# A change to a kernel

A Trainium2 kernel in Tile for eight cores. Each change is traced through the code before it is run; then its result is given, and at the end why.

## The reference

~~~python
import numpy as np
import jax
import jax.numpy as jnp
def _softmax(x, axis=-1):
    return jax.nn.softmax(x, axis=axis)
def _gelu(x):
    return jax.nn.gelu(x, approximate=True)
def _silu(x):
    return jax.nn.silu(x)
def _sigmoid(x):
    return jax.nn.sigmoid(x)
def _layernorm(x, axis=-1, eps=1e-05):
    m = jnp.mean(x, axis=axis, keepdims=True)
    v = jnp.var(x, axis=axis, keepdims=True)
    return (x - m) / jnp.sqrt(v + eps)
def _scatter_add(tgt, idx, src, axis=0):
    return tgt.at[idx].add(src)
def _segment_sum(src, seg, n):
    return jax.ops.segment_sum(src, seg, n)
kernel_name = 'mk_cond_resid_d1_seqx_r2_7f8ea8'
def setup_float32(seed: int=0):
    np.random.seed(seed)
    _w = jnp.asarray
    def _rec_inputs():
        import jax
        import jax.numpy as jnp
        _rk = jax.random.key(0)
        x = -5.722e-05 + 0.9998 * jax.random.normal(jax.random.fold_in(_rk, 1), (2, 2048, 512), jnp.float32)
        _lenS = 2048 - jax.random.randint(jax.random.fold_in(_rk, 7), (2,), 0, max(1, 2048 // 4) + 1, jnp.int32)
        _lenS2 = 2048 - jax.random.randint(jax.random.fold_in(_rk, 8), (2,), 0, max(1, 2048 // 4) + 1, jnp.int32)
        cond_1024 = -0.0142567 + 1.00875 * jax.random.normal(jax.random.fold_in(_rk, 11), (2, 512), jnp.float32)
        return (x, cond_1024)
    x, cond_1024 = _rec_inputs()
    def _L0_cond_setup():
        import jax, jax.numpy as jnp
        import numpy as np
        MODEL_DIM = 512
        NUM_HEADS = 16
        HEAD_DIM = MODEL_DIM // NUM_HEADS
        BATCH = 16
        KEY_LEN = 2048
        key = jax.random.key(0)
        ks = jax.random.split(key, 10)
        u = lambda k, shape: jax.random.uniform(k, shape, jnp.float32, -0.5, 0.5)
        return {'hidden_states': jax.random.normal(ks[0], (BATCH, 1, MODEL_DIM), jnp.float32), 'key_value_states': jax.random.normal(ks[1], (BATCH, KEY_LEN, MODEL_DIM), jnp.float32), 'Wq': u(ks[2], (MODEL_DIM, MODEL_DIM)), 'bq': u(ks[3], (MODEL_DIM,)), 'Wk': u(ks[4], (MODEL_DIM, MODEL_DIM)), 'bk': u(ks[5], (MODEL_DIM,)), 'Wv': u(ks[6], (MODEL_DIM, MODEL_DIM)), 'bv': u(ks[7], (MODEL_DIM,)), 'Wo': u(ks[8], (MODEL_DIM, MODEL_DIM)), 'bo': u(ks[9], (MODEL_DIM,))}
    _L0_cond_all = _L0_cond_setup()
    _L0_cond_in = {k: v for k, v in _L0_cond_all.items() if k in ('Wq', 'bq', 'Wk', 'bk', 'Wv', 'bv', 'Wo', 'bo')}
    del _L0_cond_all
    return {'x': x, 'cond_1024': cond_1024, 'L0_cond_Wq': _L0_cond_in['Wq'], 'L0_cond_bq': _L0_cond_in['bq'], 'L0_cond_Wk': _L0_cond_in['Wk'], 'L0_cond_bk': _L0_cond_in['bk'], 'L0_cond_Wv': _L0_cond_in['Wv'], 'L0_cond_bv': _L0_cond_in['bv'], 'L0_cond_Wo': _L0_cond_in['Wo'], 'L0_cond_bo': _L0_cond_in['bo']}
def reference_float32(x, cond_1024, L0_cond_Wq, L0_cond_bq, L0_cond_Wk, L0_cond_bk, L0_cond_Wv, L0_cond_bv, L0_cond_Wo, L0_cond_bo):
    import jax
    import jax.numpy as jnp
    def _L0_cond_ref(hidden_states, key_value_states, Wq, bq, Wk, bk, Wv, bv, Wo, bo):
        import jax, jax.numpy as jnp
        import numpy as np
        MODEL_DIM = 512
        NUM_HEADS = 16
        HEAD_DIM = MODEL_DIM // NUM_HEADS
        BATCH = 16
        KEY_LEN = 2048
        B, K = (key_value_states.shape[0], key_value_states.shape[1])
        H, Dh = (NUM_HEADS, HEAD_DIM)
        q = hidden_states @ Wq.T + bq
        k = key_value_states @ Wk.T + bk
        v = key_value_states @ Wv.T + bv
        q = q.reshape(B, 1, H, Dh).transpose(0, 2, 1, 3)
        k = k.reshape(B, K, H, Dh).transpose(0, 2, 1, 3)
        v = v.reshape(B, K, H, Dh).transpose(0, 2, 1, 3)
        q = q / jnp.sqrt(jnp.asarray(Dh, q.dtype))
        scores = jnp.einsum('bhqd,bhkd->bhqk', q, k)[:, :, 0, :]
        attn = jnp.clip(scores, 0.0, 1.0)
        context = attn[..., None] * v
        context = context.transpose(0, 2, 1, 3).reshape(B, K, H * Dh)
        output = context @ Wo.T + bo
        return output
    x = x + _L0_cond_ref(cond_1024[:, None, :], x, L0_cond_Wq, L0_cond_bq, L0_cond_Wk, L0_cond_bk, L0_cond_Wv, L0_cond_bv, L0_cond_Wo, L0_cond_bo)
    return x
_drawn_inputs = setup_float32
def setup_float32(seed=0):
    import zlib
    import numpy as np
    out = dict(_drawn_inputs(seed))
    spreads = {}
    factors = {'L0_cond_bo': 5.945}
    for name, (base, spread) in spreads.items():
        noise = np.random.default_rng([zlib.crc32(name.encode()), seed]).standard_normal(out[name].shape)
        drawn = base * np.exp(spread * noise) if base else spread * noise
        out[name] = jnp.asarray(drawn.astype(out[name].dtype))
    for name, factor in factors.items():
        out[name] = (out[name] * factor).astype(out[name].dtype)
    return out
def setup_inputs():
    return {k: jnp.asarray(v).astype(jnp.bfloat16) for k, v in setup_float32(0).items()}
def reference(**inputs):
    out = reference_float32(**{k: v.astype(jnp.float32) for k, v in inputs.items()})
    return jax.tree.map(lambda v: v.astype(jnp.bfloat16), out)
~~~

## The kernel

This version passes the check below.

~~~python
import concourse.bass as bass
from concourse import mybir
from concourse.libnrt import (
    PhysicalAddress,
    get_dma_mask_from_physical,
    logical_to_physical_core_id,
)
BF = mybir.dt.bfloat16
F32 = mybir.dt.float32
ALU = mybir.AluOpType
ACTF = mybir.ActivationFunctionType
ENG = mybir.EngineType
PIECES = [(0, 1), (1, 2), (2, 4)]
ORDER = [
    (0, 0), (1, 0), (4, 0), (0, 1), (2, 0), (1, 1), (5, 0), (3, 0), (4, 1), (6, 0), (5, 1),
    (7, 0), (2, 1), (0, 2), (1, 2), (3, 1), (4, 2), (6, 1), (5, 2), (7, 1),
    (2, 2), (3, 2), (6, 2), (7, 2),
]
def input_shard_spec():
    q = ("core_b", "hbm")
    return {
        "x": ("core_a", q, None),
        "cond_1024": ("core_a", None),
        "L0_cond_Wq": (q, None),
        "L0_cond_bq": (q,),
        "L0_cond_Wk": (q, None),
        "L0_cond_bk": (q,),
    }
def to_rank0(arm, r=None):
    base = arm.logical - arm.logical % 8
    src = arm.pa.phys if r is None else logical_to_physical_core_id(base + r, arm.node_id_4)
    phys = logical_to_physical_core_id(base, arm.node_id_4)
    mask = get_dma_mask_from_physical(src, phys)
    pa = PhysicalAddress.from_phys(phys, node_id=arm.node_id_4)
    return pa.pnc, arm.pa.rid, mask
def kernel(tc, ins, outs):
    nc = tc.nc
    out = outs[0]
    x, cond = ins["x"], ins["cond_1024"]
    Wq, bq = ins["L0_cond_Wq"], ins["L0_cond_bq"]
    Wk, bk = ins["L0_cond_Wk"], ins["L0_cond_bk"]
    Wv, bv = ins["L0_cond_Wv"], ins["L0_cond_bv"]
    Wo, bo = ins["L0_cond_Wo"], ins["L0_cond_bo"]
    P = 128
    scale = float(1.0 / (32.0 ** 0.5))
    groups = [list(range(8))]
    ov = out.rearrange("b (s p j) o -> p (b s) j o", p=P, j=4)
    with (
        tc.sbuf_pool(name="sb", bufs=1) as sb,
        tc.psum_pool(name="pt", bufs=3) as pt,
        tc.psum_pool(name="ps", bufs=1) as ps,
        tc.psum_pool(name="pv", bufs=2) as pv,
        tc.psum_pool(name="po", bufs=2) as po,
    ):
        def tl(shape, name, dt=BF):
            return sb.tile(shape, dt, name=name)
        cond_s, wq_s, wk_s = tl([P, 512], "cond_s"), tl([P, 512], "wq_s"), tl([P, 512], "wk_s")
        bq_s, bk_s = tl([P, 1], "bq_s"), tl([P, 1], "bk_s")
        bo_s, bv_s = tl([1, 512], "bo_s"), tl([P, 4], "bv_s")
        x_s = [tl([P, 1, 512], "x_s0"), tl([P, 1, 512], "x_s1"), tl([P, 2, 512], "x_s2")]
        xr = [x_s[0][:, 0], x_s[1][:, 0], x_s[2][:, 0], x_s[2][:, 1]]
        wv_s = [tl([P, 2, 512], f"wv_s{h}") for h in range(2)]
        wo_s = [tl([P, 2, 512], "wo_s0"), tl([P, 1, 512], "wo_s2"), tl([P, 1, 512], "wo_s3")]
        wor = [wo_s[0][:, 0], wo_s[0][:, 1], wo_s[1][:, 0], wo_s[2][:, 0]]
        xv = x[0].rearrange("(p j) i -> p j i", j=4)
        wvv = Wv[:, :].rearrange("(p c) i -> p c i", c=4)
        wov = Wo[:, :].rearrange("(o p) c -> p o c", p=P)
        zz = tl([P, 512], "zz")
        ones = tl([1, P], "ones")
        warm = tl([P, 1], "warm")
        ident = tl([P, P], "ident")
        hmask, hb = tl([P, 4, 2], "hmask", F32), tl([P, 4, 2], "hb")
        a_s = tl([P, 5, 8], "a_s")
        a_all = tl([P, 8, 5, 8], "a_all")
        big = tl([P, 8, 4, 512], "big")
        nc.gpsimd.dma_start(out=bk_s[:], in_=bk[:].unsqueeze(1))
        nc.gpsimd.memset(ident[:], 1.0)
        nc.gpsimd.affine_select(
            out=ident[:], in_=ident[:], compare_op=ALU.is_equal, fill=0.0,
            base=0, pattern=[[-1, P]], channel_multiplier=1,
        )
        nc.gpsimd.dma_start(out=bv_s[:], in_=bv[:].rearrange("(p c) -> p c", c=4))
        nc.gpsimd.dma_start(out=bo_s[:], in_=bo[:].unsqueeze(0))
        with (
            tc.collective(
                replica_groups=groups, shared_outs=[a_all[:], big[:]], sems=25
            ) as cc,
            tc.manual_schedule(engines={ENG.PE, ENG.Activation, ENG.DVE}),
        ):
            s_at = cc.sems[24]
            nc.vector.memset(zz[:], 0.0)
            nc.vector.memset(ones[:], 1.0)
            nc.vector.memset(warm[:], 0.0)
            nc.vector.memset(a_s[:], 0.0)
            nc.vector.memset(hmask[:], 0.0)
            for h in range(4):
                nc.vector.memset(hmask[32 * h:32 * h + 32, h], scale)
            rb = (nc.vector.partition_id() // 4) * 4
            dyn = tl([1, 8], "dyn")
            nc.vector.memset(dyn[:], 0.0)
            nc.vector.memset(dyn[:, bass.ds(rb, 4)], 1.0)
            nc.sync.dma_start(out=cond_s[:], in_=cond[:, :].broadcast_to([P, 512]))
            nc.sync.dma_start(out=wq_s[:], in_=Wq[:, :])
            nc.sync.dma_start(out=wv_s[0][:], in_=wvv[:, 0:2])
            nc.sync.dma_start(out=wk_s[:], in_=Wk[:, :])
            nc.sync.dma_start(out=bq_s[:], in_=bq[:].unsqueeze(1))
            nc.sync.dma_start(out=x_s[0][:], in_=xv[:, 0:1])
            nc.sync.dma_start(out=wv_s[1][:], in_=wvv[:, 2:4])
            nc.sync.dma_start(out=wo_s[0][:], in_=wov[:, 0:2])
            nc.sync.dma_start(out=wo_s[1][:], in_=wov[:, 2:3])
            nc.gpsimd.tensor_mul(hb[:], hmask[:], bq_s[:].unsqueeze(2).broadcast_to([P, 4, 2]))
            nc.scalar.activation(warm[:], warm[:], ACTF.Identity)
            d = po.tile([P, 512], F32, name="d", tag="o")
            def dummy(n, w=512):
                for _ in range(n):
                    nc.tensor.matmul(d[:, 0:w], zz[:, 0:P], zz[:, 0:w], start=True, stop=True)
            def copy(eng, dst, src):
                if eng == "a":
                    nc.scalar.copy(dst, src)
                else:
                    nc.vector.tensor_copy(dst, src)
            def transposes(dst_sb, blocks, eng):
                t = pt.tile([P, 4, P], BF, name="t", tag="t")
                for k, b in enumerate(blocks):
                    nc.tensor.transpose(t[:, k], b, ident[:])
                copy(eng, dst_sb, t[:])
            wvT = [tl([P, 4, P], f"wvT{c}") for c in range(4)]
            woT = [tl([P, 4, 256], f"woT{h}") for h in range(2)]
            xT = [tl([P, 4, P], f"xT{j}") for j in range(4)]
            V = [tl([P, 4, P], f"V{j}") for j in range(4)]
            attn = [tl([P, P], f"attn{j}") for j in range(4)]
            ctx = [tl([P, 4, P], f"ctx{j}") for j in range(4)]
            ot = [tl([P, b - a, 512], f"ot{k}") for k, (a, b) in enumerate(PIECES)]
            otr = [ot[0][:, 0], ot[1][:, 0], ot[2][:, 0], ot[2][:, 1]]
            def do_xT(j, eng):
                transposes(xT[j][:], [xr[j][:, i * P:(i + 1) * P] for i in range(4)], eng)
            def do_wvT(c, eng):
                transposes(wvT[c][:], [wv_s[c // 2][:, c % 2, i * P:(i + 1) * P] for i in range(4)], eng)
            def do_woT(o, eng):
                b = wor[o].rearrange("p (c f) -> p f c", f=4)
                transposes(woT[o // 2][:, :, (o % 2) * P:(o % 2 + 1) * P], [b[:, c] for c in range(4)], eng)
            vps = {}
            def do_V(j, cs):
                if cs[0] == 0:
                    vps[j] = pv.tile([P, 4, P], F32, name="v", tag="v")
                for c in cs:
                    for i in range(4):
                        nc.tensor.matmul(vps[j][:, c], wvT[c][:, i], xT[j][:, i], start=(i == 0), stop=(i == 3))
            def ev_V(j, cs):
                for c in cs:
                    nc.scalar.activation(V[j][:, c], vps[j][:, c], ACTF.Identity, bias=bv_s[:, c:c + 1])
            arep = tl([P, 5, 4, 4, 8], "arep")
            def rep():
                src = a_all[:].bitcast(F32)[:, bass.ds(rb, 4)]
                dst = arep[:].bitcast(F32)
                nc.vector.tensor_copy(
                    dst, src.rearrange("p r i h -> p i r h").unsqueeze(4).broadcast_to([P, 5, 4, 4, 4])
                )
            def do_sc(j):
                sc = ps.tile([P, P], F32, name="sc", tag="ps")
                def lhs(i, np_):
                    return arep[0:np_, i].rearrange("p r h e -> p (r h e)")
                for i in range(4):
                    nc.tensor.matmul(sc[:], lhs(i, P), xT[j][:, i], start=(i == 0), stop=False)
                nc.tensor.matmul(sc[:], lhs(4, 1), ones[:], start=False, stop=True)
                nc.vector.tensor_scalar(attn[j][:], sc[:], 0.0, 1.0, op0=ALU.max, op1=ALU.min)
            def do_ctx(j, a=0, b=4):
                nc.vector.tensor_mul(
                    ctx[j][:, a:b], V[j][:, a:b], attn[j][:].unsqueeze(1).broadcast_to([P, b - a, P])
                )
            def do_ctx_direct(j, c):
                nc.vector.scalar_tensor_tensor(
                    out=ctx[j][:, c], in0=vps[j][:, c], scalar=bv_s[:, c:c + 1], in1=attn[j][:],
                    op0=ALU.add, op1=ALU.mult,
                )
            ops = {}
            def do_out(j, h, cs=(0, 1, 2, 3)):
                if h == 0 and cs[0] == 0:
                    ops[j] = po.tile([P, 512], F32, name="o_p", tag="o")
                o = ops[j][:, h * 256:(h + 1) * 256]
                if cs[0] == 0:
                    nc.tensor.matmul(o, ones[:], bo_s[:, h * 256:(h + 1) * 256], start=True, stop=False)
                for c in cs:
                    nc.tensor.matmul(o, ctx[j][:, c], woT[h][:, c], start=False, stop=(c == 3))
            def do_add(j, a=0, b=512):
                nc.vector.tensor_add(otr[j][:, a:b], ops[j][:, a:b], xr[j][:, a:b])
            dummy(8)
            qtmp, q, qblk = tl([P, 512], "qtmp", F32), tl([P, 1], "q", F32), tl([P, 4, 2], "qblk")
            nc.vector.scalar_tensor_tensor(
                out=qtmp[:], in0=wq_s[:], scalar=1.0, in1=cond_s[:], op0=ALU.mult, op1=ALU.mult,
                accum_out=q[:],
            )
            nc.vector.tensor_scalar(qblk[:], hmask[:], q[:], None, op0=ALU.mult)
            do_wvT(0, "a")
            a_p = ps.tile([P, 5, 8], F32, name="a_p", tag="ps")
            q8, hb8 = qblk[:].rearrange("p h e -> p (h e)"), hb[:].rearrange("p h e -> p (h e)")
            for i in range(4):
                nc.tensor.matmul(a_p[:, i], wk_s[:, i * P:(i + 1) * P], q8, start=True, stop=False)
                nc.tensor.matmul(a_p[:, i], wk_s[:, i * P:(i + 1) * P], hb8, start=False, stop=True)
            nc.tensor.matmul(a_p[0:1, 4], bk_s[:], q8, start=True, stop=False)
            nc.tensor.matmul(a_p[0:1, 4], bk_s[:], hb8, start=False, stop=True)
            nc.vector.tensor_copy(a_s[:, 0:4], a_p[:, 0:4])
            nc.vector.tensor_copy(a_s[0:1, 4], a_p[0:1, 4])
            for t in (wo_s[2], x_s[1], x_s[2]):
                nc.vector.tensor_copy(t[0:1, 0, 0:1], a_s[0:1, 4, 0:1])
            nc.sync.dma_start(out=wo_s[2][:], in_=wov[:, 3:4])
            nc.sync.dma_start(out=x_s[1][:], in_=xv[:, 1:2])
            nc.sync.dma_start(out=x_s[2][:], in_=xv[:, 2:4])
            inc = cc.remote_dma_broadcast_einops(
                a_all[:].rearrange("p r i h -> p r (i h)"), a_s[:].rearrange("p i h -> p (i h)"),
                remote_sem=s_at, repeat="R p f -> S p R f",
            )
            cc.wait_inc(s_at, inc, acquire=[a_all[:]])
            do_xT(0, "a")
            do_wvT(1, "v")
            do_wvT(2, "v")
            do_wvT(3, "a")
            do_V(0, (0, 1, 2, 3))
            ev_V(0, (0, 1, 2, 3))
            rep()
            do_woT(0, "a")
            do_sc(0)
            do_woT(1, "v")
            do_ctx(0, 0, 2)
            do_ctx(0, 2, 4)
            do_woT(2, "a")
            do_out(0, 0)
            do_add(0, 0, 256)
            do_woT(3, "v")
            do_xT(1, "a")
            do_out(0, 1)
            do_add(0, 256, 512)
            do_V(1, (0, 1, 2, 3))
            ev_V(1, (0, 1, 2, 3))
            do_sc(1)
            do_xT(2, "v")
            do_ctx(1)
            do_xT(3, "a")
            do_V(2, (0, 1))
            do_out(1, 0)
            do_out(1, 1)
            do_add(1)
            do_V(2, (2, 3))
            ev_V(2, (0, 1, 2, 3))
            do_sc(2)
            do_ctx(2)
            do_V(3, (0, 1))
            do_out(2, 0)
            do_out(2, 1)
            do_add(2)
            do_V(3, (2, 3))
            ev_V(3, (0, 1, 2, 3))
            do_sc(3)
            do_ctx(3)
            do_out(3, 0)
            do_out(3, 1)
            do_add(3)
            for arm in tc.SwitchCoreId([ENG.Pool, ENG.SP], n=512):
                r = arm.logical % 8
                if r == 0:
                    for s, k in ORDER:
                        a, b = PIECES[k]
                        if s == 0:
                            nc.sync.dma_start(out=ov[:, 0, a:b], in_=ot[k][:])
                        else:
                            n = bin(to_rank0(arm, s)[2]).count("1")
                            cc.wait_inc(cc.sems[s * 3 + k], n, acquire=[big[:, s, a:b]])
                            nc.sync.dma_start(out=ov[:, s, a:b], in_=big[:, s, a:b])
                else:
                    pnc, rid, mask = to_rank0(arm)
                    for k, (a, b) in enumerate(PIECES):
                        cc.remote_dma(
                            big[:, r, a:b], ot[k][:], remote_sem=cc.sems[r * 3 + k],
                            pid=pnc, routing_id=rid, dma_engine_mask=mask,
                        )
~~~

## The check

Each version is built for the chip and then run in the instruction-level simulator with its race detector on. The run must end, and the outputs must be finite and agree with the reference within bounds. A version can fail by a data race, a semaphore race, a deadlock, NaN or inf, wrong values, a read of memory that it has not written, or a refusal by the build. The simulator fills memory that was never written with NaN and refuses most reads of bytes that still belong to an earlier tile. Tile gives a tile its slot at its first write; tiles of one tag take their slots in the order in which the code first writes them, while other ready work may be reordered; a deadlock over slots is found when the kernel is built. The race detector takes semaphore waits and drains, with what follows from them, as order. Queue order serves between TensorE's matmuls and transposes, except in the row-tile case below; on another engine it does not order a compute instruction's write after an earlier compute instruction's read, whatever the distance. It also counts as data races, when nothing orders them, two engines on one PSUM bank and 32-partition quadrant, reads included; two matmuls from different row tiles of one tiling mode into one bank and quadrant; and two Pool instructions in which different Q7 cores both read or both write the same 16 partitions, the cores being counted from each operand's start partition. A wait on an engine's compute instruction covers its earlier compute instructions. Most reads of SBUF or PSUM bytes last written under another tensor's name are refused, padding included.

## Change 1, to the kernel above

~~~diff
--- before.py
+++ after.py
@@ -56,7 +56,7 @@
             return sb.tile(shape, dt, name=name)
         cond_s, wq_s, wk_s = tl([P, 512], "cond_s"), tl([P, 512], "wq_s"), tl([P, 512], "wk_s")
         bq_s, bk_s = tl([P, 1], "bq_s"), tl([P, 1], "bk_s")
-        bo_s, bv_s = tl([1, 512], "bo_s"), tl([P, 4], "bv_s")
+        bo_s, bv_s = tl([P, 512], "bo_s"), tl([P, 4], "bv_s")
         x_s = [tl([P, 1, 512], "x_s0"), tl([P, 1, 512], "x_s1"), tl([P, 2, 512], "x_s2")]
         xr = [x_s[0][:, 0], x_s[1][:, 0], x_s[2][:, 0], x_s[2][:, 1]]
         wv_s = [tl([P, 2, 512], f"wv_s{h}") for h in range(2)]
@@ -66,7 +66,7 @@
         wvv = Wv[:, :].rearrange("(p c) i -> p c i", c=4)
         wov = Wo[:, :].rearrange("(o p) c -> p o c", p=P)
         zz = tl([P, 512], "zz")
-        ones = tl([1, P], "ones")
+        ones = tl([P, P], "ones")
         warm = tl([P, 1], "warm")
         ident = tl([P, P], "ident")
         hmask, hb = tl([P, 4, 2], "hmask", F32), tl([P, 4, 2], "hb")
@@ -80,7 +80,7 @@
             base=0, pattern=[[-1, P]], channel_multiplier=1,
         )
         nc.gpsimd.dma_start(out=bv_s[:], in_=bv[:].rearrange("(p c) -> p c", c=4))
-        nc.gpsimd.dma_start(out=bo_s[:], in_=bo[:].unsqueeze(0))
+        nc.gpsimd.dma_start(out=bo_s[0:1, :], in_=bo[:].unsqueeze(0))
         with (
             tc.collective(
                 replica_groups=groups, shared_outs=[a_all[:], big[:]], sems=25
@@ -90,6 +90,7 @@
             s_at = cc.sems[24]
             nc.vector.memset(zz[:], 0.0)
             nc.vector.memset(ones[:], 1.0)
+            nc.vector.memset(bo_s[:], 0.0)
             nc.vector.memset(warm[:], 0.0)
             nc.vector.memset(a_s[:], 0.0)
             nc.vector.memset(hmask[:], 0.0)
@@ -140,15 +141,18 @@
                 b = wor[o].rearrange("p (c f) -> p f c", f=4)
                 transposes(woT[o // 2][:, :, (o % 2) * P:(o % 2 + 1) * P], [b[:, c] for c in range(4)], eng)
             vps = {}
-            def do_V(j, cs):
-                if cs[0] == 0:
-                    vps[j] = pv.tile([P, 4, P], F32, name="v", tag="v")
-                for c in cs:
+            def do_V(j, h):
+                vps[j, h] = pv.tile([P, 2, P], F32, name="v", tag="v")
+                for c in range(2):
                     for i in range(4):
-                        nc.tensor.matmul(vps[j][:, c], wvT[c][:, i], xT[j][:, i], start=(i == 0), stop=(i == 3))
-            def ev_V(j, cs):
-                for c in cs:
-                    nc.scalar.activation(V[j][:, c], vps[j][:, c], ACTF.Identity, bias=bv_s[:, c:c + 1])
+                        nc.tensor.matmul(
+                            vps[j, h][:, c], wvT[2 * h + c][:, i], xT[j][:, i], start=(i == 0), stop=(i == 3)
+                        )
+            def ev_V(j, h):
+                for c in (2 * h, 2 * h + 1):
+                    nc.scalar.activation(
+                        V[j][:, c], vps[j, h][:, c % 2], ACTF.Identity, bias=bv_s[:, c:c + 1]
+                    )
             arep = tl([P, 5, 4, 4, 8], "arep")
             def rep():
                 src = a_all[:].bitcast(F32)[:, bass.ds(rb, 4)]
@@ -162,16 +166,11 @@
                     return arep[0:np_, i].rearrange("p r h e -> p (r h e)")
                 for i in range(4):
                     nc.tensor.matmul(sc[:], lhs(i, P), xT[j][:, i], start=(i == 0), stop=False)
-                nc.tensor.matmul(sc[:], lhs(4, 1), ones[:], start=False, stop=True)
+                nc.tensor.matmul(sc[:], lhs(4, P), ones[:], start=False, stop=True)
                 nc.vector.tensor_scalar(attn[j][:], sc[:], 0.0, 1.0, op0=ALU.max, op1=ALU.min)
             def do_ctx(j, a=0, b=4):
                 nc.vector.tensor_mul(
                     ctx[j][:, a:b], V[j][:, a:b], attn[j][:].unsqueeze(1).broadcast_to([P, b - a, P])
-                )
-            def do_ctx_direct(j, c):
-                nc.vector.scalar_tensor_tensor(
-                    out=ctx[j][:, c], in0=vps[j][:, c], scalar=bv_s[:, c:c + 1], in1=attn[j][:],
-                    op0=ALU.add, op1=ALU.mult,
                 )
             ops = {}
             def do_out(j, h, cs=(0, 1, 2, 3)):
@@ -201,56 +200,62 @@
             nc.tensor.matmul(a_p[0:1, 4], bk_s[:], hb8, start=False, stop=True)
             nc.vector.tensor_copy(a_s[:, 0:4], a_p[:, 0:4])
             nc.vector.tensor_copy(a_s[0:1, 4], a_p[0:1, 4])
-            for t in (wo_s[2], x_s[1], x_s[2]):
-                nc.vector.tensor_copy(t[0:1, 0, 0:1], a_s[0:1, 4, 0:1])
-            nc.sync.dma_start(out=wo_s[2][:], in_=wov[:, 3:4])
-            nc.sync.dma_start(out=x_s[1][:], in_=xv[:, 1:2])
-            nc.sync.dma_start(out=x_s[2][:], in_=xv[:, 2:4])
             inc = cc.remote_dma_broadcast_einops(
                 a_all[:].rearrange("p r i h -> p r (i h)"), a_s[:].rearrange("p i h -> p (i h)"),
                 remote_sem=s_at, repeat="R p f -> S p R f",
             )
+            for t in (wo_s[2], x_s[1], x_s[2]):
+                nc.gpsimd.tensor_copy(t[0:1, 0, 0:1], a_s[0:1, 4, 0:1])
+            nc.sync.dma_start(out=wo_s[2][:], in_=wov[:, 3:4])
+            nc.sync.dma_start(out=x_s[1][:], in_=xv[:, 1:2])
+            nc.sync.dma_start(out=x_s[2][:], in_=xv[:, 2:4])
             cc.wait_inc(s_at, inc, acquire=[a_all[:]])
-            do_xT(0, "a")
-            do_wvT(1, "v")
+            do_xT(0, "v")
+            do_wvT(1, "a")
             do_wvT(2, "v")
             do_wvT(3, "a")
-            do_V(0, (0, 1, 2, 3))
-            ev_V(0, (0, 1, 2, 3))
+            do_V(0, 0)
+            ev_V(0, 0)
+            do_V(0, 1)
+            ev_V(0, 1)
             rep()
-            do_woT(0, "a")
+            do_woT(0, "v")
             do_sc(0)
-            do_woT(1, "v")
+            do_woT(1, "a")
             do_ctx(0, 0, 2)
             do_ctx(0, 2, 4)
-            do_woT(2, "a")
+            do_woT(2, "v")
             do_out(0, 0)
             do_add(0, 0, 256)
-            do_woT(3, "v")
+            do_woT(3, "a")
             do_xT(1, "a")
             do_out(0, 1)
+            do_sc(1)
             do_add(0, 256, 512)
-            do_V(1, (0, 1, 2, 3))
-            ev_V(1, (0, 1, 2, 3))
-            do_sc(1)
+            do_V(1, 0)
+            do_V(1, 1)
+            ev_V(1, 0)
+            ev_V(1, 1)
+            do_ctx(1)
             do_xT(2, "v")
-            do_ctx(1)
             do_xT(3, "a")
-            do_V(2, (0, 1))
+            do_sc(2)
+            do_V(2, 0)
+            do_V(2, 1)
+            ev_V(2, 0)
+            ev_V(2, 1)
             do_out(1, 0)
             do_out(1, 1)
             do_add(1)
-            do_V(2, (2, 3))
-            ev_V(2, (0, 1, 2, 3))
-            do_sc(2)
             do_ctx(2)
-            do_V(3, (0, 1))
+            do_sc(3)
+            do_V(3, 0)
+            do_V(3, 1)
+            ev_V(3, 0)
+            ev_V(3, 1)
             do_out(2, 0)
             do_out(2, 1)
             do_add(2)
-            do_V(3, (2, 3))
-            ev_V(3, (0, 1, 2, 3))
-            do_sc(3)
             do_ctx(3)
             do_out(3, 0)
             do_out(3, 1)
~~~

### Trace

1. The diff in its order.
   - `bo_s` goes from [1, 512] to [P, 512]. It is 1 KiB per partition either way.
   - `ones` goes from [1, P] to [P, P].
   - The `bo` DMA now targets `bo_s[0:1, :]`.
   - New: `nc.vector.memset(bo_s[:], 0.0)` inside the collective block.
   - `do_V`/`ev_V` work on halves: tag "v" tiles are [P, 2, P] F32, eight allocations over 2 slots.
   - `do_sc` contracts its last matmul over 128 rows, with `lhs(4, P)` against the full `ones`.
   - `do_ctx_direct` is removed.
   - The three one-element copies move from DVE before the broadcast to Pool after it.
   - Transposes swap evacuation engines, and the calls are reordered.

2. `bo_s`: who writes row 0, and in what order? The code first has `nc.gpsimd.dma_start(out=bo_s[0:1, :], in_=bo[:].unsqueeze(0))`, before the `with (tc.collective(...` block. Later, inside the block and after `memset(ones[:], 1.0)`, comes `nc.vector.memset(bo_s[:], 0.0)`. The memset covers partitions 0 to 127, so row 0 is included. The two writes overlap in 1,024 bytes of partition 0. Tile records write-after-write dependencies in the order written, so the memset waits for the DMA's completion and then zeroes row 0. That gives no race, but the final content is zero on all 128 rows.

3. Does any later line load `bo` again? The three loads moved to the end of the broadcast section go to `wo_s[2]`, `x_s[1]` and `x_s[2]`. None of the other sync loads names `bo_s`. The only further use is the read in `do_out`: `nc.tensor.matmul(o, ones[:], bo_s[:, h * 256:(h + 1) * 256], start=True, stop=False)`. With K = 128, every output element is the sum over p of 1.0 * 0 = 0. So the bias term is absent for all j in 0..3 and both halves, on all eight cores.

4. How large is the loss? Setup gives `bo` uniform in ±0.5 times 5.945, so up to 2.97 with a standard deviation near 1.72. Each v entry sums 512 products of unit x and weights of variance 1/12, so its deviation is near 6.5. With attention near 0 or 1 about half the time, the output deviation is near sqrt(512 * 0.5 * 42.7 / 12), about 30. The error is a fixed offset per column, present in every row, of about 6 percent of the output's spread. This is finite, systematic and far above bf16 rounding. The exact bounds are not printed.

5. `ones` and `lhs(4, P)`: are rows 1 to 127 of slot 4 defined? `nc.vector.memset(a_s[:], 0.0)` zeroes [P, 5, 8]. Then only `a_s[0:1, 4]` is written in that slot. The broadcast sends all partitions of `a_s`, and `rep()` copies all of them to `arep`. Rows 1 to 127 contribute 0 * 1, so the sum equals the old K = 1 product. The operands match at 128 partitions.

6. PSUM room: pt 3, ps 1, pv 2 and po 2 make 8 banks. A [P, 2, P] F32 tile is 1 KiB, padded to one bank, so the count stays 8.

7. Slots of tag "v": can they lock up? (0,0) takes one and (0,1) the other; `ev_V(0, 0)` and `ev_V(0, 1)` are written before `do_V(1, 0)`. V(1,0) and V(1,1) reuse them after those reads. V(2,*) needs `ev_V(1,*)`, which stand earlier on the Activation queue, needing only PE work already issued. V(3,*) likewise follows `ev_V(2,*)`. Every release precedes its need.

8. Tag "ps" has one slot: `a_p`, then sc 0 to 3. sc(1) needs attn0, which DVE does before `do_ctx(0, 0, 2)`. sc(2) needs attn1, written on DVE ahead of `do_add(0, 256, 512)`. For sc(3), attn2 stands on DVE before `do_add(1)`, and PE issues out(1) before sc(3). After that DVE has ctx2 (needing V2), attn3, add2, ctx3 and add3, while PE has sc(3), V3, out(2) and out(3). These lists have no cycle. Tag "o": out(2) reuses the slot of out(0), whose two adds stand before it.

9. Moved copies: `nc.gpsimd.tensor_copy(t[0:1, 0, 0:1], a_s[0:1, 4, 0:1])` is SBUF to SBUF, legal for Pool. It reads what DVE wrote, across engines, so Tile puts a semaphore there. The DMAs that follow overwrite `t` whole, after a tracked write-after-write wait. The broadcast and these copies both only read `a_s`. The three destinations are distinct tensors, all starting at partition 0, so each 16-partition group keeps the same Q7 core.

10. The `do_ctx_direct` removal leaves no caller in the printed code. The `vps[j, h]` keys match between `do_V` and `ev_V`: c = 2h, 2h+1 with `c % 2` = 0, 1, and `wvT[2 * h + c]` covers 0 to 3. The engine swaps change only "a" and "v", each able to read PSUM and write bf16 to SBUF.

11. Weighing. The one fault found is the memset written after the load of the same row. It holds on every schedule, because tracked order fixes the zero as the last write. The reordered slots and Pool copies close by their lines, and the zeros are defined data, so no NaN or unwritten read arises. The run should end with finite outputs that lack `bo` in every column, hence a mismatch with the reference.

Verdict before the run: it gives wrong values (chance of passing: 4 in 100).

### Result

The version gave wrong values.

~~~text
AssertionError: relative error 5.873806e-02 > 2e-2
assert 0.058738058602490144 < 0.02
~~~

## Trying a fix

Steps 2 and 3 already found it: `nc.vector.memset(bo_s[:], 0.0)` follows the `bo` load and zeroes row 0. The reported 0.058738 against 0.02 matches step 4's roughly 6 percent. The repair tried here writes the zeros before the load; padding and K = 128 stay.

~~~diff
--- before.py
+++ after.py
@@ -81,4 +81,5 @@
         )
         nc.gpsimd.dma_start(out=bv_s[:], in_=bv[:].rearrange("(p c) -> p c", c=4))
+        nc.gpsimd.memset(bo_s[:], 0.0)
         nc.gpsimd.dma_start(out=bo_s[0:1, :], in_=bo[:].unsqueeze(0))
         with (
@@ -91,5 +92,4 @@
             nc.vector.memset(zz[:], 0.0)
             nc.vector.memset(ones[:], 1.0)
-            nc.vector.memset(bo_s[:], 0.0)
             nc.vector.memset(warm[:], 0.0)
             nc.vector.memset(a_s[:], 0.0)
~~~

The Pool memset now precedes the load, and Tile makes the DMA wait for it, so row 0 ends as `bo` and rows 1 to 127 as zero. No tile, bank or semaphore count changes. The memset starts at partition 0 like the `ident` one, so Q7 cores agree. The remaining risk is a smaller numerical or ordering fault that the missing bias masked; the trace's other steps leave little room for one. Chance of passing: 93 in 100.

The patched version passed the check.

The run confirms that with the zeros written before the load of `bo`, all values agree within the bound; the patched version was not run on a chip. The patch cures the fault: the load becomes the last write of row 0. It adds only the DMA's wait for the fill and moves the fill from DVE to Pool. The 128-row contraction stays. The printed code shows no other zero fill after a load.

## Why change 1 failed

The rule is that Tile keeps overlapping writes in the order written, so the last writer in the code decides the content. Before change 1 `bo_s` was [1, 512], with the DMA as its one writer, so no fill could land on the bias. A chip would be harmed too: the tracked order makes the program itself discard `bo`.

The trace in hindsight. Steps 2 to 4 decided it, and they hold: memset after load, no second load, and an offset of "about 6 percent". The patched version differs from the failing one only in the place and the engine of the memset, so its pass settles in the simulator the doubts of steps 5 to 9 about the slots, the Pool copies and K = 128. Step 4 rested on an estimate, and the bound was not printed before the run.

To carry over. When a fill and a load write overlapping bytes of a tile, as after widening it with padding rows, check that the fill stands before the load in the code, or that it leaves out the live bytes, since Tile keeps the written order of overlapping writes.
